# A change to a kernel

A Trainium2 kernel in raw Bass. Each change is traced through the code before it is run; then its result is given, and at the end why.

## The inputs

From the reference program:

~~~python
kernel_name = 'mk_seq_postln_d1_jaxref_r8_19f16a'
~~~

The reference program's inputs, by name, type and shape:

~~~text
L0_attn_x: float32 [8, 1024, 128]
L0_attn_w_q: float32 [128, 128]
L0_attn_b_q: float32 [128]
L0_attn_w_k: float32 [128, 128]
L0_attn_b_k: float32 [128]
L0_attn_w_v: float32 [128, 128]
L0_attn_b_v: float32 [128]
L0_attn_w_out: float32 [128, 128]
L0_attn_b_out: float32 [128]
L0_ffn_Wr: float32 [128, 16]
L0_ffn_br: float32 [16]
L0_ffn_W1: float32 [16, 128, 128]
L0_ffn_b1: float32 [16, 128]
L0_ffn_g1: float32 [16, 128]
L0_ffn_be1: float32 [16, 128]
L0_ffn_W2: float32 [16, 128, 128]
L0_ffn_b2: float32 [16, 128]
~~~

## The kernel

This version passes the check below. Parts that the changes do not touch are left out, as marked.

~~~python
from contextlib import ExitStack
import concourse.bass as bass
from concourse import mybir
F32 = mybir.dt.float32
F32R = mybir.dt.float32r
BF16 = mybir.dt.bfloat16
I32 = mybir.dt.int32
U32 = mybir.dt.uint32
ALU = mybir.AluOpType
ACT = mybir.ActivationFunctionType
AX = mybir.AxisListType
P = 128
EPS = 1e-5
def wait(engine, sem, value):
    if isinstance(value, int) and value <= 0:
        return
    engine.wait_ge(sem, value)
class Chain:
    def __init__(self, engine, sem):
        self.engine, self.sem, self.base, self.steps = engine, sem, 0, 0
    def then(self, instruction):
        instruction.then_inc(self.sem, 1)
        self.steps += 1
    def sync(self, behind=0):
        wait(self.engine, self.sem, self.base + self.steps - behind)
    def enter(self, per_iteration, i):
        self.outer, self.per = self.base + self.steps, per_iteration
        self.base, self.steps = self.outer + i * per_iteration, 0
    def leave(self, iterations):
        assert self.steps == self.per, self.steps
        self.base, self.steps = self.outer + iterations * self.per, 0
# ... lines 32 to 40 left out
def walk_groups(engine, groups, step, lead, tail, enter=None, leave=None):
# ... lines 42 to 53 left out
def post_ln_moe_layer(nc, x, w_q, b_q, w_k, b_k, w_v, b_v, w_out, b_out,
                      w_r, b_r, w_1, b_1, g_1, be_1, w_2, b_2, out):
    NB, S, D = x.shape
    E = w_r.shape[1]
    H = w_1.shape[2]
    N = NB * S
    TILES = S // P
    CHUNK = 4
    CHUNKS = NB * TILES // CHUNK
    CW = CHUNK * P
    KT = S // P
    assert D == P and H == P and TILES == 2 * CHUNK and NB % 2 == 0
    SCALE = float(D) ** -0.5
    REGION = N + P
    ROW = D + 4
# ... lines 69 to 71 left out
    with ExitStack() as ctx, ExitStack() as late:
        def sb(name, shape, dt=F32, stack=None):
            return (stack or ctx).enter_context(nc.sbuf_tensor(name, shape, dt))
        def sem(name):
            return ctx.enter_context(nc.semaphore(name))
        routed = nc.dram_tensor("routed_rows", [E * REGION, ROW], F32).ap()
        chosen = nc.dram_tensor("expert_rows", [2 * N, D], F32).ap()
        x_v = x.rearrange("n (p j) d -> n p j d", p=P)
        out_v = out.rearrange("n (p c j) d -> n c p j d", p=P, c=2)
        chosen_v = chosen.rearrange("(n p c j k) d -> n c p j k d", n=NB, p=P, c=2, k=2)
        ident = sb("ident", [P, P])
# ... lines 83 to 89 left out
        ones = sb("ones", [P, P])
        x1_all = sb("x1_all", [P, CHUNKS, CHUNK, D])
        g_rows = sb("g_rows", [E, 2, H])
        g_cols = sb("g_cols", [P, 2, E])
        minus_half = sb("minus_half", [P, CHUNK])
        region_start = sb("region_start", [P, E])
        pad_row = sb("pad_row", [P, ROW])
        base = sb("base", [P, 2, E])
# ... lines 98 to 103 stand in the diff
        tab = sb("tab", [P, 8, E])
        tab_i = sb("tab_i", [P, E], I32)
        per_tile = sb("per_tile", [P, 2, E])
        per_tile2 = sb("per_tile2", [P, 2, E])
        tile_cols = sb("tile_cols", [P, 4])
        expert_cols = sb("expert_cols", [P, 2, P])
        expert_of_tile = sb("expert_of_tile", [P, 2 * P])
        with ExitStack() as early:
            def sb1(name, shape, dt=F32):
                return sb(name, shape, dt, early)
            w_rows = [sb1(f"w_rows{i}", [P, D]) for i in range(4)]
            wT = sb1("wT", [P, 2, D])
            woutT = sb1("woutT", [P, D])
            wvo = sb1("wvo", [P, D])
            bq = sb1("bq", [P, 1])
            bk = sb1("bk", [P, 1])
            bv = sb1("bv", [P, 1])
            bv_cols = sb1("bv_cols", [P, P])
            bout_bc = sb1("bout_bc", [P, D])
            bvo_bc = sb1("bvo_bc", [P, D])
# ... lines 124 to 129 left out
            x_tok = [sb1(f"x_tok{i}", [P, TILES, D]) for i in range(2)]
            xT = sb1("xT", [P, S])
            qkT_hi = [[sb1(f"{n}T_hi{i}", [P, S], F32R) for n in "qk"] for i in range(2)]
            qkT_lo = [[sb1(f"{n}T_lo{i}", [P, S], F32R) for n in "qk"] for i in range(2)]
# ... lines 134 to 141 left out
            summed = sb1("summed", [P, CHUNK, D])
            x1 = [sb1(f"x1_{i}", [P, CHUNK, ROW]) for i in range(2)]
# ... lines 144 to 158 left out
        def sb2(name, shape, dt=F32):
            return sb(name, shape, dt, late)
# ... lines 161 to 163 left out
        normed = [sb2(f"normed{i}", [P, CHUNK, H]) for i in range(2)]
        actT = [sb2(f"actT{i}", [P, CW]) for i in range(2)]
        row_out = [sb2(f"row_out{i}", [P, CHUNK, D]) for i in range(2)]
        is_second = sb2("is_second", [P, CHUNK])
        dest_f = sb2("dest_f", [P, CHUNK])
        gate_part = sb2("gate_part", [P, 3, CHUNK])
        dest = [sb2(f"dest{i}", [P, CHUNK], U32) for i in range(4)]
# ... lines 171 to 191 stand in the diff
             "mask_ready exp_ready rank_ready rank_taken place_ready pad_ready pad_in "
             "table_pe table_ready pool_const cols_ready").split()]
        x_in = [sem(f"x_in{i}") for i in range(2)]
        res_in = [sem(f"res_in{i}") for i in range(2)]
        scattered = [sem(f"scattered{i}") for i in range(2)]
        x1_kept = sem("x1_kept")
        rows_in = [sem(f"rows_in{i}") for i in range(4)]
        (in_turned, inT_ready, hidden_ready, ev_ready, er_ready, normed_ready, norm_turned,
         actT_ready, result_ready) = [sem(n) for n in (
             "in_turned inT_ready hidden_ready ev_ready er_ready normed_ready norm_turned "
             "actT_ready result_ready").split()]
# ... lines 203 to 212 stand in the diff
        def expert_registers(engine, name, groups):
            return [engine.alloc_register(f"{name}{i}") for i in range(CHUNK * groups)]
        def load_experts(engine, registers, group):
            n = len(registers)
            engine.load(registers, tile_table[0:1, bass.ds(group * CHUNK, n)])
# ... lines 218 to 234 stand in the diff
            sp.dma_start(b2_row[:], b_2.rearrange("(a e) h -> a e h", a=1)).then_inc(expert_in, 16)
            def batch(n, p, load=True):
                for c in range(2):
                    wait(sp, attn_taken, 2 * n + c - 1)
                    sp.dma_start(x_res[c][:], x_v[n][:, CHUNK * c:CHUNK * (c + 1), :]).then_inc(res_in[c], 16)
                if load:
                    wait(sp, proj_filled, 8 * n + 2)
                    sp.dma_start(x_tok[p][:], x_v[n + 2]).then_inc(x_in[p], 16)
# ... lines 243 to 251 left out
            for e0 in range(0, E, 4):
                sp.load(ends, base_i[0:1, e0:e0 + 4])
                for i, r in enumerate(ends):
                    e = e0 + i
                    start = sp.snap(r, min_val=e * REGION, max_val=e * REGION + N)
                    sp.dma_start(routed[bass.ds(start, P), :], pad_row[:]).then_inc(pad_in, 16)
            sp.wait_ge(table_ready, 1)
            sp.wait_ge(pad_in, 16 * E)
            for c in range(2):
                sp.wait_ge(scattered[c], 16 * 2 * CHUNK * (CHUNKS // 2))
            row_registers = [sp.alloc_register(f"row{i}") for i in range(CHUNK)]
            def rows(g):
# ... lines 264 to 266 left out
                wait(sp, in_turned, g.number - 3)
                wait(sp, ev_ready, g.number - 3)
                for t, r in enumerate(row_registers):
                    row = sp.snap(r, min_val=0, max_val=E * REGION - P)
                    sp.dma_start(row_in[g.quarter][:, t, :],
                                 routed[bass.ds(row, P), :]).then_inc(rows_in[g.quarter], 16)
# ... lines 273 to 275 left out
            def pair_rows(n, c):
                wait(sp, pair_mixed, 2 * n + c - 1)
                sp.dma_start(pair[c][:], chosen_v[n][c]).then_inc(pair_in[c], 16)
            def store(n, c):
                sp.wait_ge(final_ready, 2 * n + c + 1)
                sp.dma_start(out_v[n][c], final[c][:]).then_inc(final_out[c], 16)
# ... lines 282 to 292 left out
            for c in range(2):
                sp.wait_ge(final_out[c], 16 * NB)
        @block.gpsimd
        def _(pool):
            def hold():
                pool.sem_inc(pool_held, 1)
            pool.iota(iota_i[:, 0:P], [[1, P]], base=0, channel_multiplier=0).then_inc(iota_done, 1)
            pool.iota(iota_i[:, P:P + 1], [[1, 1]], base=0, channel_multiplier=1).then_inc(iota_done, 1)
            pool.memset(minus_half[:], -0.5).then_inc(pool_const, 1)
            pool.memset(ones_h[:], 1.0).then_inc(pool_const, 1)
            pool.memset(pad_row[:], 0.0).then_inc(pool_const, 1)
            pool.memset(x1[0][:], 0.0).then_inc(pool_const, 1)
            pool.memset(x1[1][:], 0.0).then_inc(pool_const, 1)
            pool.wait_ge(pool_const, 5)
# ... lines 307 to 312 stand in the diff
                for t in range(CHUNK):
                    for s in range(2):
                        pool.indirect_dma_start(
# ... lines 316 to 326 stand in the diff
                if g.within(GROUPS):
                    pool.wait_ge(ev_ready, g.number + 1)
                    wait(pool, normed_ready, g.number - 1)
                    pool.tensor_tensor(rstd[:, g.parity, :], var[:, g.parity, :], minus_half[:],
                                       ALU.pow).then_inc(er_ready, 1)
                g = g.ahead(-2)
                if g.within(GROUPS):
                    pool.wait_ge(result_taken, g.number + 1)
                    hold()
                    for t in range(CHUNK):
                        pool.indirect_dma_start(
                            chosen, bass.IndirectOffsetOnAxis(ap=dest[g.quarter][:, t:t + 1], axis=0),
                            row_out[g.parity][:, t, :], None, bounds_check=2 * N - 1,
                            oob_is_err=False).then_inc(delivered[g.parity], 16)
            walk_groups(pool, GROUPS, expert_step, 0, 2)
            def mix(k, n, c):
                pool.wait_ge(pair_in[c], 16 * (n + 1))
# ... lines 344 to 368 stand in the diff
            pe.wait_ge(ident_ready, 1)
# ... lines 370 to 401 stand in the diff
                wait(pe, probs_ready, s - 1)
                q = slice(j * P, (j + 1) * P)
                for h in range(2):
                    k = slice(h * CW, (h + 1) * CW)
                    mm = three_passes(scores[j % 2][:, h, :], qkT_hi[p][0][:, q], qkT_lo[p][0][:, q],
                                      qkT_hi[p][1][:, k], qkT_lo[p][1][:, k])
                mm.then_inc(scores_ready, 1)
            def turn(s, j):
                pe.wait_ge(probs_ready, s + 1)
                for h in range(2):
                    wait(pe, pT_ready, 2 * (s - 1) + h + 1)
                    for t in range(4):
                        k = 4 * h + t
                        mm = pe.transpose(turned[:, h, t * P:(t + 1) * P],
                                          probs[j % 2][:, k * P:(k + 1) * P], ident[:])
                    mm.then_inc(turned_ready, 1)
            def weigh(C, c, vp, r):
                if r == 0:
                    pe.wait_ge(pT_ready, 8 * (C + 1))
                    wait(pe, attnT_copied, C)
                for k in (2 * r, 2 * r + 1):
                    mm = pe.matmul(value_sum[:], v[vp][:, k, :], pT[c][:, k, :], start=(k == 0), stop=(k == KT - 1))
                if r == 3:
                    mm.then_inc(values_ready, 1)
            def turn_back(C):
                pe.wait_ge(attnT_copied, C + 1)
                for t in range(CHUNK):
                    mm = pe.transpose(work[:, t * P:(t + 1) * P], attnT[:, t * P:(t + 1) * P], ident[:])
                mm.then_inc(attn_ready, 1)
            def turn_x1(C, c):
                pe.wait_ge(x1_ready, C + 1)
                for t in range(CHUNK):
                    mm = pe.transpose(work[:, t * P:(t + 1) * P], x1[c][:, t, 0:D], ident[:])
                mm.then_inc(x1_turned, 1)
            def router(C):
                pe.wait_ge(x1T_ready, C + 1)
                for t in range(CHUNK):
                    mm = pe.matmul(work[:, t * E:(t + 1) * E], x1T[:, t * P:(t + 1) * P], wr_sb[:],
                                   start=True, stop=True)
                mm.then_inc(logits_ready, 1)
            def rank_picks(C):
# ... lines 443 to 445 left out
                for t in range(CHUNK):
                    after = CHUNK - t
                    mm = pe.matmul(work[:, (t + 1) * E:(CHUNK + 1) * E].rearrange("p (t e) -> p t e", t=after),
                                   ones_h[:], picked_h[:, t:t + 1, :].to_broadcast([P, after, E]),
                                   start=False, stop=(t == CHUNK - 1))
                mm.then_inc(rank_ready, 1)
            def route(C, c, r):
                if r == 0 and live(C - 2):
                    turn_back(C - 2)
                if r == 1 and live(C - 3):
                    rank_picks(C - 3)
                if r == 2 and live(C - 2):
                    turn_x1(C - 2, c)
                if r == 3 and live(C - 2):
                    router(C - 2)
            def work_free(C, r):
                if r == 0:
                    wait(pe, logits_taken, C - 2)
                if r == 1:
                    wait(pe, attn_taken, C - 1)
                if r == 2:
                    wait(pe, rank_taken, C - 2)
                if r == 3:
                    wait(pe, x1T_ready, C - 1)
            def batch(n, m, p, score_next=True, project_next=True):
                for j in range(TILES):
# ... lines 472 to 476 left out
                    elif score_next:
                        pe.wait_ge(proj_taken, 8 * (n + 1) + 6)
                        score(s + 1, 1 - p, 0)
                    if project_next:
                        if isinstance(n, int):
                            pe.wait_ge(proj_taken, 8 * (n + 1) + j)
                        work_free(C, r)
                        project(n + 1, m + p, 1 - p, j)
                    if live(C - 1):
                        if r == 0 and c == 1:
                            pe.wait_ge(proj_taken, 8 * (n + 1))
                        weigh(C - 1, 1 - c, (1 - p) if c == 0 else p, r)
                    if project_next:
                        if live(C - 2):
                            pe.wait_ge(proj_taken, 8 * (n + 1) + j + 1)
                    else:
# ... lines 493 to 503 stand in the diff
                batch(2 * i + 2, i + 1, 0)
                batch(2 * i + 3, i + 1, 1)
            batch(NB - 2, NB // 2 - 1, 0)
            batch(NB - 1, NB // 2 - 1, 1, score_next=False, project_next=False)
            for C in (CHUNKS, CHUNKS + 1):
                for r in range(4):
                    if C == CHUNKS:
# ... lines 511 to 514 left out
            rank_picks(CHUNKS - 1)
            pe.wait_ge(cols_ready, 2)
            for i in range(4):
                mm = pe.matmul(work[0:1, i * P:(i + 1) * P], tile_cols[:, i:i + 1], ident[:], start=True, stop=True)
            mm.then_inc(table_pe, 1)
            pe.wait_ge(cols_ready, 4)
            for i in range(2):
                mm = pe.matmul(value_sum[:, i * P:(i + 1) * P], expert_cols[:, i, :], ident[:], start=True, stop=True)
            mm.then_inc(table_pe, 1)
            pe.wait_ge(table_ready, 1)
            registers = expert_registers(pe, "expert", 3)
            def turn_rows(g):
                pe.wait_ge(rows_in[g.quarter], 16 * CHUNK * (g.fours + 1))
                wait(pe, inT_ready, g.number - 1)
                for t in range(CHUNK):
                    mm = pe.transpose(scores[g.parity][:, 0, t * P:(t + 1) * P], row_in[g.quarter][:, t, 0:D], ident[:])
                mm.then_inc(in_turned, 1)
            def first_product(g, experts):
                p = g.parity
                pe.wait_ge(inT_ready, g.number + 1)
                wait(pe, ev_ready, g.number - 1)
                for t in range(CHUNK):
                    mm = pe.matmul(scores[p][:, 1, t * H:(t + 1) * H], inT[p][:, t * P:(t + 1) * P],
                                   w1_sb[:, bass.ds(experts[t], 1), :], start=True, stop=True)
                mm.then_inc(hidden_ready, 1)
            def turn_hidden(g):
                p = g.parity
                pe.wait_ge(normed_ready, g.number + 1)
                for t in range(CHUNK):
                    mm = pe.transpose(turned[:, p, t * P:(t + 1) * P], normed[p][:, t, :], ident[:])
                mm.then_inc(norm_turned, 1)
            def second_bias(g, experts):
                wait(pe, result_taken, g.number - 1)
# ... lines 548 to 551 left out
            def second_product(g, experts):
                pe.wait_ge(actT_ready, g.number + 1)
                dst = (value_sum, work)[g.parity]
                for t in range(CHUNK):
                    mm = pe.matmul(dst[:, t * D:(t + 1) * D], actT[g.parity][:, t * P:(t + 1) * P],
                                   w2_sb[:, bass.ds(experts[t], 1), :], start=False, stop=(t == CHUNK - 1))
                mm.then_inc(result_ready, 1)
# ... lines 559 to 577 left out
                if last.within(GROUPS):
                    second_product(last, experts_last)
            walk_groups(pe, GROUPS, expert_step, 2, 1)
# ... lines 581 to 597 stand in the diff
                wait(act, turned_ready, 2 * (s - 1))
                act.activation(probs[j % 2][:], scores[j % 2][:].rearrange("p a b -> p (a b)"), ACT.Exp,
                               bias=minus_max[:, j % 2:j % 2 + 1],
                               accum_out=total[:, zp * TILES + j:zp * TILES + j + 1]).then_inc(probs_ready, 1)
            def take_turned(s, C, c, r):
                if r == 0:
                    wait(act, values_ready, C - 1)
                for h in range(2):
                    act.wait_ge(turned_ready, 2 * s + h + 1)
                    act.copy(pT[c][:, 4 * h:4 * h + 4, r * P:(r + 1) * P],
                             turned[:, h, :].rearrange("p (k q) -> p k q", k=4)).then_inc(pT_ready, 1)
            def copy_values(C):
# ... lines 610 to 625 stand in the diff
                for j in range(TILES):
                    c, r = j // CHUNK, j % CHUNK
                    s, C = TILES * n + j, 2 * n + c
                    take_turned(s, C, c, r)
                    if project_next:
                        project(n + 1, 1 - p, j)
                    if j < TILES - 1:
# ... lines 633 to 639 stand in the diff
            batch(0, 0)
            batch(1, 1)
            with act.Fori(0, BATCH_LOOPS) as i:
                batch(2 * i + 2, 0)
                batch(2 * i + 3, 1)
            batch(NB - 2, 0)
# ... lines 646 to 653 stand in the diff
            def take_rows(g):
                act.wait_ge(in_turned, g.number + 1)
                wait(act, hidden_ready, g.number - 1)
                act.copy(inT[g.parity][:], scores[g.parity][:, 0, :]).then_inc(inT_ready, 1)
            def gelu(g, experts):
                p = g.parity
                act.wait_ge(norm_turned, g.number + 1)
                for t in range(CHUNK):
                    a = act.activation(actT[p][:, t * P:(t + 1) * P], turned[:, p, t * P:(t + 1) * P], ACT.Gelu,
                                       bias=g_cols[:, 1, bass.ds(experts[t], 1)],
                                       scale=g_cols[:, 0, bass.ds(experts[t], 1)])
                a.then_inc(actT_ready, 1)
            def weigh_results(g):
# ... lines 667 to 672 left out
                for t in range(CHUNK):
                    a = act.activation(row_out[p][:, t, :], src[:, t * D:(t + 1) * D], ACT.Copy,
                                       scale=gate[g.quarter][:, t:t + 1])
                a.then_inc(result_taken, 1)
            def expert_step(g):
# ... lines 678 to 680 left out
                if last.within(GROUPS):
                    gelu(last, load_experts(act, registers, last.number))
# ... lines 683 to 700 stand in the diff
            then, sync = chain.then, chain.sync
            def hold():
                dve.sem_inc(dve_held, 1)
            dve.wait_ge(iota_done, 2)
# ... lines 705 to 708 left out
            dve.tensor_scalar(ident[:], column[:], partition[:, 0:1], None, ALU.is_equal).then_inc(ident_ready, 1)
            then(dve.tensor_scalar(before[:], column[:], partition[:, 0:1], None, ALU.is_gt))
            then(dve.memset(ones[:], 1.0))
            then(dve.memset(picked_h[:], 0.0))
            then(dve.tensor_scalar(region_start[:], expert_ids[:], float(REGION), None, ALU.mult))
            sync()
            then(dve.tensor_copy(base[:, 0, :], region_start[:]))
            for c in range(2):
# ... lines 717 to 753 stand in the diff
                dve.wait_ge(scores_ready, s + 1)
                dve.tensor_reduce(minus_max[:, j % 2:j % 2 + 1], scores[j % 2][:], AX.XY, ALU.max,
                                  negate=True).then_inc(max_ready, 1)
            def attention_rows(C, c, zp, k):
# ... lines 758 to 769 left out
                for t in range(CHUNK):
                    then(dve.bn_stats(stats[:, 0, t, :], summed[:, t, :]))
                sync()
                hold()
# ... lines 774 to 779 stand in the diff
                dve.wait_ge(logits_ready, C + 1)
                dve.tensor_tensor(logits[:], work[:, 0:CHUNK * E].rearrange("p (t e) -> p t e", t=CHUNK),
                                  br_bc[:].rearrange("p (a e) -> p a e", a=1).to_broadcast([P, CHUNK, E]),
                                  ALU.add).then_inc(logits_taken, 1)
                dve.wait_ge(logits_taken, C + 1)
                hold()
# ... lines 786 to 804 left out
                dve.tensor_tensor(picked_h[:, 0:CHUNK, :], picked[:, 0], picked[:, 1], ALU.add).then_inc(mask_ready, 1)
            def take_ranks(C, c):
                dve.wait_ge(rank_ready, C + 1)
                then(dve.tensor_tensor(base[:, 1 - c, :], base[:, c, :], work[:, CHUNK * E:(CHUNK + 1) * E], ALU.add))
                dve.tensor_tensor(rank[:], work[:, 0:CHUNK * E].rearrange("p (t e) -> p t e", t=CHUNK),
                                  base[:, c:c + 1, :].to_broadcast([P, CHUNK, E]), ALU.add).then_inc(rank_taken, 1)
            def place_rows(C, c):
# ... lines 812 to 829 left out
                sync(behind=1)
                then(dve.tensor_scalar(gate_sum[:, 2, :], gate_sum[:, 2, :], 1e-9, None, ALU.max))
                then(dve.tensor_scalar(row_ids[:, c, :], row_ids[:, c, :], 2.0 * S, None, ALU.add))
                sync(behind=1)
                then(dve.reciprocal(gate_sum[:, 3, :], gate_sum[:, 2, :]))
                sync()
# ... lines 836 to 848 stand in the diff
                if r == 1 and live(C - 2):
# ... lines 850 to 858 stand in the diff
                for j in range(TILES):
                    c, r = j // CHUNK, j % CHUNK
# ... lines 861 to 863 left out
                        maximum(s + 1, j + 1)
                    elif score_next:
# ... lines 866 to 879 stand in the diff
            batch(NB - 2, 0)
            batch(NB - 1, 1, score_next=False, project_next=False)
# ... lines 882 to 888 stand in the diff
            sync()
            end = base[:, 0, :]
            dve.tensor_copy(base_i[:], end).then_inc(pad_ready, 1)
            count, count_i = tab[:, 0, :], tab_i
            then(dve.tensor_tensor(count, end, region_start[:], ALU.subtract))
            sync()
            then(dve.tensor_scalar(count, count, float(P - 1), None, ALU.add))
# ... lines 896 to 937 left out
            for i in range(2):
                dve.tensor_scalar(expert_cols[:, i, :], ones[:], tile_cols[:, i:i + 1], None,
                                  ALU.mult).then_inc(cols_ready, 1)
            dve.wait_ge(table_pe, 1)
            dve.tensor_copy(tile_table[:], work[0:1, :]).then_inc(table_ready, 1)
            dve.wait_ge(table_pe, 2)
            then(dve.tensor_copy(expert_of_tile[:], value_sum[:, 0:2 * P]))
            dve.wait_ge(table_ready, 1)
            sync()
            registers = expert_registers(dve, "expert", 1)
            def hidden_rows(g, experts):
                p, q = g.parity, g.quarter
                dve.wait_ge(hidden_ready, g.number + 1)
                wait(dve, normed_ready, g.number - 1)
                for t in range(CHUNK):
                    then(dve.tensor_tensor(hidden[p][:, t, :], scores[p][:, 1, t * H:(t + 1) * H],
                                           b1_bc[:, bass.ds(experts[t], 1), :].rearrange("p a h -> p (a h)"), ALU.add))
# ... lines 955 to 974 left out
                dve.tensor_scalar(var[:, p, :], mean_var[:, p, :, 1], EPS, None, ALU.add).then_inc(ev_ready, 1)
                sync()
                dve.tensor_tensor(gate[q][:], gate_part[:, 0, :], gate_part[:, 2, :], ALU.add).then_inc(gate_ready, 1)
            def norm_rows(g):
                p = g.parity
                dve.wait_ge(er_ready, g.number + 1)
                wait(dve, norm_turned, g.number - 1)
# ... lines 982 to 990 left out
                if g.within(GROUPS):
                    hidden_rows(g, experts)
# ... lines 993 to 1020 stand in the diff
def kernel(**inputs):
    import numpy as _np
# ... lines 1023 to 1036 left out
~~~

## The check

Each version is built for the chip and then run in the instruction-level simulator with its race detector on. The run must end, and the outputs must be finite and agree with the reference within bounds. A version can fail by a data race, a semaphore race, a deadlock, NaN or inf, wrong values, a read of memory that it has not written, or a refusal by the build. The simulator fills memory that was never written with NaN and refuses most reads of bytes that still belong to an earlier tile.

## Change 1, to the kernel above

~~~diff
--- before.py
+++ after.py
@@ -98,6 +98,8 @@
         base_i = sb("base_i", [P, E], I32)
         tile_table = sb("tile_table", [1, 4 * P], I32)
         var = sb("var", [P, 2, CHUNK])
+        minus_mean = sb("minus_mean", [P, 2, CHUNK])
+        shift = sb("shift", [P, 2, CHUNK])
         rstd = sb("rstd", [P, 2, CHUNK])
         stats = sb("stats", [P, 2, CHUNK, 6])
         mean_var = sb("mean_var", [P, 2, CHUNK, 2])
@@ -171,21 +173,18 @@
         gate = [sb2(f"gate{i}", [P, CHUNK]) for i in range(4)]
         pair = [sb2(f"pair{i}", [P, CHUNK, 2, D]) for i in range(2)]
         mixed = [sb2(f"mixed{i}", [P, CHUNK, D]) for i in range(2)]
-        total_row = [sb2(f"total_row{i}", [P, CHUNK, D]) for i in range(2)]
-        shift = sb2("shift", [P, 2, CHUNK])
-        minus_mean = sb2("minus_mean", [P, 2, CHUNK])
         final = [sb2(f"final{i}", [P, CHUNK, D]) for i in range(2)]
         scores = [ctx.enter_context(nc.psum_tensor(f"scores{i}", [P, 2, 512], F32)) for i in range(2)]
         turned = ctx.enter_context(nc.psum_tensor("turned", [P, 2, 512], F32))
         value_sum = ctx.enter_context(nc.psum_tensor("value_sum", [P, 512], F32))
         work = ctx.enter_context(nc.psum_tensor("work", [P, 512], F32))
-        (weights_in, consts_in, expert_in, iota_done, ident_ready, setup_pe, setup_dve,
+        (weights_in, consts_in, expert_in, gains_in, iota_done, ident_ready, setup_pe, setup_dve,
          proj_filled, proj_split, proj_taken, scores_ready, max_ready, probs_ready, turned_ready,
          pT_ready, values_ready, attnT_copied, attn_ready, attn_taken,
          var_ready, rstd_ready, x1_ready, x1_turned, x1T_ready, logits_ready, logits_taken,
          mask_ready, exp_ready, rank_ready, rank_taken, place_ready, pad_ready, pad_in,
          table_pe, table_ready, pool_const, cols_ready) = [sem(n) for n in (
-             "weights_in consts_in expert_in iota_done ident_ready setup_pe setup_dve "
+             "weights_in consts_in expert_in gains_in iota_done ident_ready setup_pe setup_dve "
              "proj_filled proj_split proj_taken scores_ready max_ready probs_ready turned_ready "
              "pT_ready values_ready attnT_copied attn_ready attn_taken "
              "var_ready rstd_ready x1_ready x1_turned x1T_ready logits_ready logits_taken "
@@ -203,10 +202,16 @@
         result_taken, gate_ready = sem("result_taken"), sem("gate_ready")
         delivered = [sem(f"delivered{i}") for i in range(2)]
         pair_in = [sem(f"pair_in{i}") for i in range(2)]
-        pair_mixed, fv_ready, fr_ready, final_ready = [sem(n) for n in "pair_mixed fv_ready fr_ready final_ready".split()]
+        pair_mixed, fv_ready, fr_ready, shift_ready, final_ready = [
+            sem(n) for n in "pair_mixed fv_ready fr_ready shift_ready final_ready".split()]
         final_out = [sem(f"final_out{i}") for i in range(2)]
         dve_chain, dve_held, pool_held = sem("dve_chain"), sem("dve_held"), sem("pool_held")
         BATCH_LOOPS = (NB - 4) // 2
+        def projection_bank(n, j):
+            if isinstance(n, int) and n == 0:
+                return (turned[:, 0, :], turned[:, 1, :], scores[0][:, 0, :], scores[0][:, 1, :],
+                        scores[1][:, 0, :], scores[1][:, 1, :])[j % 6]
+            return work
         def live(chunk):
             return not isinstance(chunk, int) or chunk >= 0
         block = ctx.enter_context(nc.Block())
@@ -218,17 +223,17 @@
             return [engine.snap(r, min_val=0, max_val=E - 1) for r in registers]
         @block.sync
         def _(sp):
-            sp.dma_start(x_tok[0][:], x_v[0]).then_inc(x_in[0], 16)
             for i, w in enumerate((w_q, w_k, w_v, w_out)):
                 sp.dma_start(w_rows[i][:], w).then_inc(weights_in, 16)
+            sp.dma_start(x_tok[0][:], x_v[0]).then_inc(x_in[0], 16)
             for dst, b in ((bq, b_q), (bk, b_k), (bv, b_v)):
                 sp.dma_start(dst[:], b.rearrange("(d a) -> d a", a=1)).then_inc(consts_in, 16)
             sp.dma_start(bout_bc[:], b_out.rearrange("(a d) -> a d", a=1).to_broadcast([P, D])).then_inc(consts_in, 16)
             sp.dma_start(wr_sb[:], w_r).then_inc(consts_in, 16)
             sp.dma_start(br_bc[:], b_r.rearrange("(a d) -> a d", a=1).to_broadcast([P, E])).then_inc(consts_in, 16)
+            sp.dma_start(g_rows[:, 0, :], g_1).then_inc(gains_in, 16)
+            sp.dma_start(g_rows[:, 1, :], be_1).then_inc(gains_in, 16)
             sp.dma_start(x_tok[1][:], x_v[1]).then_inc(x_in[1], 16)
-            sp.dma_start(g_rows[:, 0, :], g_1).then_inc(expert_in, 16)
-            sp.dma_start(g_rows[:, 1, :], be_1).then_inc(expert_in, 16)
             sp.dma_start(w1_sb[:], w_1.rearrange("e i h -> i e h")).then_inc(expert_in, 16)
             sp.dma_start(w2_sb[:], w_2.rearrange("e i h -> i e h")).then_inc(expert_in, 16)
             sp.dma_start(b1_bc[:], b_1.rearrange("(a e) h -> a e h", a=1).to_broadcast([P, E, H])).then_inc(expert_in, 16)
@@ -307,6 +312,12 @@
             def scale(C):
                 pool.wait_ge(var_ready, C + 1)
                 pool.tensor_tensor(rstd[:, 0, :], var[:, 0, :], minus_half[:], ALU.pow).then_inc(rstd_ready, 1)
+                pool.wait_ge(rstd_ready, 2 * C + 1)
+                pool.tensor_tensor(shift[:, 0, :], minus_mean[:, 0, :], rstd[:, 0, :], ALU.mult).then_inc(rstd_ready, 1)
+            def keep(C, c):
+                pool.wait_ge(x1_ready, C + 1)
+                pool.tensor_copy(x1_all[:, bass.ds(C, 1), :, :].rearrange("p a t d -> p (a t) d"),
+                                 x1[c][:, :, 0:D]).then_inc(x1_kept, 1)
             def scatter(C, c):
                 pool.wait_ge(place_ready, C + 1)
                 hold()
@@ -316,11 +327,14 @@
                             routed, bass.IndirectOffsetOnAxis(ap=place[c][:, s, t:t + 1], axis=0),
                             x1[c][:, t, :], None).then_inc(scattered[c], 16)
             scale(0)
+            keep(0, 0)
             with pool.Fori(0, CHUNKS // 2 - 1) as i:
                 for c in range(2):
                     scale(2 * i + c + 1)
+                    keep(2 * i + c + 1, 1 - c)
                     scatter(2 * i + c, c)
             scale(CHUNKS - 1)
+            keep(CHUNKS - 1, 1)
             scatter(CHUNKS - 2, 0)
             scatter(CHUNKS - 1, 1)
             def expert_step(g):
@@ -344,25 +358,20 @@
                 wait(pool, fv_ready, k - 1)
                 pool.tensor_tensor(mixed[c][:], pair[c][:, :, 0, :], pair[c][:, :, 1, :],
                                    ALU.add).then_inc(pair_mixed, 1)
-            def scale(k, c):
+            def final_scale(k, c):
                 pool.wait_ge(fv_ready, k + 1)
                 wait(pool, final_ready, k - 1)
                 pool.tensor_tensor(rstd[:, c, :], var[:, c, :], minus_half[:], ALU.pow).then_inc(fr_ready, 1)
-                pool.wait_ge(fr_ready, 2 * k + 1)
-                pool.tensor_tensor(shift[:, c, :], minus_mean[:, c, :], rstd[:, c, :],
-                                   ALU.mult).then_inc(fr_ready, 1)
-            def pair_of_chunks(n):
-                mix(2 * n + 1, n, 1)
-                scale(2 * n, 0)
-                mix(2 * n + 2, n + 1, 0)
-                scale(2 * n + 1, 1)
-            mix(0, 0, 0)
-            pair_of_chunks(0)
+            for k in range(4):
+                mix(k, k // 2, k % 2)
+                if k >= 2:
+                    final_scale(k - 2, k % 2)
             with pool.Fori(0, NB - 2) as i:
-                pair_of_chunks(i + 1)
-            mix(2 * NB - 1, NB - 1, 1)
-            scale(2 * NB - 2, 0)
-            scale(2 * NB - 1, 1)
+                for c in range(2):
+                    mix(2 * i + 4 + c, i + 2, c)
+                    final_scale(2 * i + 2 + c, c)
+            for c in range(2):
+                final_scale(2 * NB - 2 + c, c)
         @block.tensor
         def _(pe):
             pe.wait_ge(weights_in, 64)
@@ -370,32 +379,37 @@
             for i, src in enumerate((0, 1, 3)):
                 mm = pe.transpose(work[:, i * P:(i + 1) * P], w_rows[src][:], ident[:])
             mm.then_inc(setup_pe, 1)
-            pe.wait_ge(setup_dve, 1)
-            pe.matmul(value_sum[:, 0:D], w_rows[2][:], woutT[:], start=True, stop=True)
-            pe.matmul(value_sum[:, D:2 * D], bv_cols[:], woutT[:], start=True, stop=True)
-            pe.wait_ge(expert_in, 96)
-            for i in range(2):
-                mm = pe.transpose(value_sum[:, 2 * D + i * E:2 * D + (i + 1) * E], g_rows[:, i, :], ident[0:E, 0:E])
-            mm.then_inc(setup_pe, 1)
-            pe.wait_ge(setup_dve, 4)
+            def values_setup():
+                pe.wait_ge(setup_dve, 2)
+                pe.matmul(value_sum[:, 0:D], w_rows[2][:], woutT[:], start=True, stop=True)
+                pe.matmul(value_sum[:, D:2 * D], bv_cols[:], woutT[:], start=True, stop=True)
+                pe.wait_ge(gains_in, 32)
+                for i in range(2):
+                    mm = pe.transpose(value_sum[:, 2 * D + i * E:2 * D + (i + 1) * E], g_rows[:, i, :],
+                                      ident[0:E, 0:E])
+                mm.then_inc(setup_pe, 1)
+                pe.wait_ge(setup_dve, 5)
             def three_passes(dst, a_hi, a_lo, b_hi, b_lo, start=True, stop=True):
                 pe.matmul(dst, a_hi, b_hi, start=start, stop=False)
                 pe.matmul(dst, a_hi, b_lo, start=False, stop=False)
                 return pe.matmul(dst, a_lo, b_hi, start=False, stop=stop)
             def project(n, m, p, j):
+                bank = projection_bank(n, j)
                 h = j % 2
                 cols = slice(h * CW, (h + 1) * CW)
                 if j < 2:
                     pe.wait_ge(x_in[p], 16 * (m + 1))
                     for t in range(CHUNK):
-                        mm = pe.transpose(work[:, t * P:(t + 1) * P], x_tok[p][:, h * CHUNK + t, :], ident[:])
+                        mm = pe.transpose(bank[:, t * P:(t + 1) * P], x_tok[p][:, h * CHUNK + t, :], ident[:])
                 elif j < 6:
                     k = (j - 2) // 2
                     pe.wait_ge(proj_taken, 8 * n + 2)
-                    mm = pe.matmul(work[:], wT[:, k, :], xT[:, cols], start=True, stop=True)
+                    if isinstance(n, int) and n == 0:
+                        pe.wait_ge(setup_dve, 1)
+                    mm = pe.matmul(bank[:], wT[:, k, :], xT[:, cols], start=True, stop=True)
                 else:
                     for t in range(CHUNK):
-                        mm = pe.matmul(work[:, t * D:(t + 1) * D],
+                        mm = pe.matmul(bank[:, t * D:(t + 1) * D],
                                        xT[:, h * CW + t * P:h * CW + (t + 1) * P], wvo[:], start=True, stop=True)
                 mm.then_inc(proj_filled, 1)
             def score(s, p, j):
@@ -493,11 +507,12 @@
                         work_free(C, r)
                     route(C, c, r)
             for j in range(TILES):
-                if j:
-                    pe.wait_ge(proj_taken, j)
+                if j == 6:
+                    values_setup()
                 project(0, 0, 0, j)
+            pe.wait_ge(proj_taken, 6)
+            score(0, 0, 0)
             pe.wait_ge(proj_taken, 8)
-            score(0, 0, 0)
             batch(0, 0, 0)
             batch(1, 0, 1)
             with pe.Fori(0, BATCH_LOOPS) as i:
@@ -581,17 +596,18 @@
         @block.scalar
         def _(act):
             act.preload_act_table(ACT.Exp)
-            act.wait_ge(setup_dve, 4)
             def project(n, p, j):
-                h = j % 2
+                h, bank = j % 2, projection_bank(n, j)
                 cols = slice(h * CW, (h + 1) * CW)
                 if j < 6:
                     act.wait_ge(proj_filled, 8 * n + j + 1)
                 if j < 2:
-                    act.copy(xT[:, cols], work[:]).then_inc(proj_taken, 1)
+                    act.copy(xT[:, cols], bank[:]).then_inc(proj_taken, 1)
                 elif j < 6:
                     k = (j - 2) // 2
-                    act.activation(qkT_hi[p][k][:, cols], work[:], ACT.Identity,
+                    if isinstance(n, int) and n == 0:
+                        act.wait_ge(setup_dve, 2)
+                    act.activation(qkT_hi[p][k][:, cols], bank[:], ACT.Identity,
                                    bias=(bq, bk)[k][:, 0:1]).then_inc(proj_split, 1)
             def exponent(s, j, zp):
                 act.wait_ge(max_ready, s + 1)
@@ -610,16 +626,23 @@
                 act.wait_ge(values_ready, C + 1)
                 wait(act, attn_ready, C)
                 act.copy(attnT[:], value_sum[:]).then_inc(attnT_copied, 1)
-            def route(C, c, r):
+            def normalise(C, c, k):
+                act.wait_ge(rstd_ready, 2 * C + 2)
+                wait(act, scattered[c], 16 * 2 * CHUNK * k)
+                for t in range(CHUNK):
+                    a = act.activation(x1[c][:, t, 0:D], summed[:, t, :], ACT.Identity,
+                                       bias=shift[:, 0, t:t + 1], scale=rstd[:, 0, t:t + 1])
+                a.then_inc(x1_ready, 1)
+            def route(C, c, r, k):
                 if r == 1 and live(C - 3):
                     act.wait_ge(mask_ready, C - 2)
                     act.activation(expd[:], shifted[:], ACT.Exp).then_inc(exp_ready, 1)
+                if r == 1 and live(C - 2) and k is not None:
+                    normalise(C - 2, c, k)
                 if r == 2 and live(C - 2):
                     act.wait_ge(x1_turned, C - 1)
                     wait(act, logits_ready, C - 2)
                     act.copy(x1T[:], work[:]).then_inc(x1T_ready, 1)
-                    act.copy(x1_all[:, bass.ds(C - 2, 1), :, :].rearrange("p a t d -> p (a t) d"),
-                             x1[c][:, :, 0:D]).then_inc(x1_kept, 1)
                 if r == 3 and live(C - 1) and (not isinstance(C, int) or C <= CHUNKS):
                     copy_values(C - 1)
             def batch(n, p, score_next=True, project_next=True):
@@ -633,7 +656,7 @@
                         exponent(s + 1, j + 1, p)
                     elif score_next:
                         exponent(s + 1, 0, 1 - p)
-                    route(C, c, r)
+                    route(C, c, r, n - 1)
             for j in range(TILES):
                 project(0, 0, j)
             exponent(0, 0, 0)
@@ -646,8 +669,8 @@
             batch(NB - 1, 1, score_next=False, project_next=False)
             for C in (CHUNKS, CHUNKS + 1):
                 for r in range(4):
-                    route(C, C % 2, r)
-            route(CHUNKS + 2, 0, 1)
+                    route(C, C % 2, r, NB - 1)
+            route(CHUNKS + 2, 0, 1, None)
             act.preload_act_table(ACT.Gelu)
             act.wait_ge(table_ready, 1)
             registers = expert_registers(act, "expert", 1)
@@ -683,18 +706,18 @@
                 if g.ahead(2).within(GROUPS):
                     take_rows(g.ahead(2))
             walk_groups(act, GROUPS, expert_step, 2, 2)
-            def normalise(k, n, c):
-                act.wait_ge(fr_ready, 2 * k + 2)
+            def final_rows(k, n, c):
+                act.wait_ge(shift_ready, k + 1)
                 wait(act, final_out[c], 16 * n)
                 for t in range(CHUNK):
-                    a = act.activation(final[c][:, t, :], total_row[c][:, t, :], ACT.Identity,
-                                       bias=shift[:, c, t:t + 1], scale=rstd[:, c, t:t + 1])
+                    a = act.activation(final[c][:, t, :], x1_all[:, bass.ds(k, 1), t, :].rearrange("p a d -> p (a d)"),
+                                       ACT.Identity, bias=shift[:, c, t:t + 1], scale=rstd[:, c, t:t + 1])
                 a.then_inc(final_ready, 1)
             for c in range(2):
-                normalise(c, 0, c)
+                final_rows(c, 0, c)
             with act.Fori(0, NB - 1) as i:
                 for c in range(2):
-                    normalise(2 * i + 2 + c, i + 1, c)
+                    final_rows(2 * i + 2 + c, i + 1, c)
         @block.vector
         def _(dve):
             chain = Chain(dve, dve_chain)
@@ -717,37 +740,36 @@
                 for t in range(CHUNK):
                     then(dve.tensor_scalar(row_ids[:, c, t:t + 1], partition[:], 2.0 * TILES,
                                            2.0 * (CHUNK * c + t), ALU.mult, ALU.add))
-            dve.wait_ge(pool_const, 5)
-            then(dve.memset(pad_row[:, D:D + 1], 2.0 * N))
-            then(dve.memset(pad_row[:, D + 1:D + 2], -1.0))
-            dve.wait_ge(consts_in, 96)
-            then(dve.tensor_scalar(bq[:], bq[:], SCALE, None, ALU.mult))
-            then(dve.tensor_scalar(bv_cols[:], ones[:], bv[:, 0:1], None, ALU.mult))
+            sync()
             dve.wait_ge(setup_pe, 1)
             then(dve.tensor_scalar(wT[:, 0, :], work[:, 0:D], SCALE, None, ALU.mult))
             then(dve.tensor_copy(wT[:, 1, :], work[:, D:2 * D]))
             dve.tensor_copy(woutT[:], work[:, 2 * D:3 * D]).then_inc(setup_dve, 1)
-            dve.wait_ge(setup_pe, 2)
-            dve.tensor_copy(wvo[:], value_sum[:, 0:D]).then_inc(setup_dve, 1)
-            dve.tensor_tensor(bvo_bc[:], value_sum[:, D:2 * D], bout_bc[:], ALU.add).then_inc(setup_dve, 1)
-            dve.tensor_copy(g_cols[:], value_sum[:, 2 * D:2 * D + 2 * E].rearrange("p (a e) -> p a e", a=2))\
-                .then_inc(setup_dve, 1)
-            dve.wait_ge(setup_dve, 4)
-            sync()
+            dve.wait_ge(consts_in, 96)
+            then(dve.tensor_scalar(bq[:], bq[:], SCALE, None, ALU.mult))
+            dve.tensor_scalar(bv_cols[:], ones[:], bv[:, 0:1], None, ALU.mult).then_inc(setup_dve, 1)
+            sync()
+            def take_values_setup():
+                dve.wait_ge(setup_pe, 2)
+                dve.tensor_copy(wvo[:], value_sum[:, 0:D]).then_inc(setup_dve, 1)
+                dve.tensor_tensor(bvo_bc[:], value_sum[:, D:2 * D], bout_bc[:], ALU.add).then_inc(setup_dve, 1)
+                dve.tensor_copy(g_cols[:], value_sum[:, 2 * D:2 * D + 2 * E].rearrange("p (a e) -> p a e", a=2))\
+                    .then_inc(setup_dve, 1)
+                dve.wait_ge(setup_dve, 5)
             def project(n, p, j):
-                h = j % 2
+                h, bank = j % 2, projection_bank(n, j)
                 cols = slice(h * CW, (h + 1) * CW)
                 if 2 <= j < 6:
                     k = (j - 2) // 2
                     dve.wait_ge(proj_split, 4 * n + j - 1)
-                    dve.scalar_tensor_tensor(out=qkT_lo[p][k][:, cols], in0=work[:], scalar=(bq, bk)[k][:, 0:1],
+                    dve.scalar_tensor_tensor(out=qkT_lo[p][k][:, cols], in0=bank[:], scalar=(bq, bk)[k][:, 0:1],
                                              in1=qkT_hi[p][k][:, cols].bitcast(F32), op0=ALU.add,
                                              op1=ALU.subtract).then_inc(proj_taken, 1)
                 elif j >= 6:
                     dve.wait_ge(proj_filled, 8 * n + j + 1)
                     wait(dve, values_ready, 2 * (n - 2) + 2)
                     dve.tensor_tensor(v[p][:, h * CHUNK:(h + 1) * CHUNK, :],
-                                      work[:].rearrange("p (t d) -> p t d", t=CHUNK),
+                                      bank[:].rearrange("p (t d) -> p t d", t=CHUNK),
                                       bvo_bc[:].rearrange("p (a d) -> p a d", a=1).to_broadcast([P, CHUNK, D]),
                                       ALU.add).then_inc(proj_taken, 1)
             def maximum(s, j):
@@ -774,6 +796,7 @@
                 for t in range(CHUNK):
                     then(dve.bn_aggr(mean_var[:, 0, t, :], stats[:, 0, t, :]))
                 sync()
+                then(dve.tensor_scalar(minus_mean[:, 0, :], mean_var[:, 0, :, 0], -1.0, None, ALU.mult))
                 dve.tensor_scalar(var[:, 0, :], mean_var[:, 0, :, 1], EPS, None, ALU.add)\
                     .then_inc(var_ready, 1)
             def pick_experts(C, c):
@@ -836,13 +859,6 @@
                 dve.tensor_tensor(x1[c][:, :, D + 2:D + 4], gate_p[:],
                                   gate_sum[:, 3, :].rearrange("p (t a) -> p t a", a=1).to_broadcast([P, CHUNK, 2]),
                                   ALU.mult).then_inc(place_ready, 1)
-            def normalise(C, c, k):
-                dve.wait_ge(rstd_ready, C + 1)
-                wait(dve, scattered[c], 16 * 2 * CHUNK * k)
-                for t in range(CHUNK):
-                    a = dve.tensor_scalar(x1[c][:, t, 0:D], summed[:, t, :], mean_var[:, 0, t, 0:1],
-                                          rstd[:, 0, t:t + 1], ALU.subtract, ALU.mult)
-                a.then_inc(x1_ready, 1)
             def route_before(C, c, r, zp, k):
                 if r == 0 and live(C - 3):
                     pick_experts(C - 3, 1 - c)
@@ -850,9 +866,7 @@
                     attention_rows(C - 2, c, zp, k)
                 if r == 2 and live(C - 3):
                     take_ranks(C - 3, 1 - c)
-            def route_after(C, c, r, k):
-                if r == 1 and live(C - 2):
-                    normalise(C - 2, c, k)
+            def route_after(C, c, r):
                 if r == 2 and live(C - 3):
                     place_rows(C - 3, 1 - c)
             def batch(n, p, score_next=True, project_next=True):
@@ -866,14 +880,19 @@
                         maximum(s + 1, 0)
                     if project_next:
                         project(n + 1, 1 - p, j)
-                    route_after(C, c, r, n - 1)
+                    route_after(C, c, r)
             for j in range(TILES):
+                if j == 6:
+                    take_values_setup()
                 project(0, 0, j)
             maximum(0, 0)
+            dve.wait_ge(pool_const, 5)
+            then(dve.memset(pad_row[:, D:D + 1], 2.0 * N))
+            then(dve.memset(pad_row[:, D + 1:D + 2], -1.0))
             batch(0, 0)
             batch(1, 1)
             with dve.Fori(0, BATCH_LOOPS) as i:
-                chain.enter(4 * 36, i)
+                chain.enter(4 * 37, i)
                 batch(2 * i + 2, 0)
                 batch(2 * i + 3, 1)
             chain.leave(BATCH_LOOPS)
@@ -882,7 +901,7 @@
             for C in (CHUNKS, CHUNKS + 1):
                 for r in range(4):
                     route_before(C, C % 2, r, 1, NB - 1)
-                    route_after(C, C % 2, r, NB - 1)
+                    route_after(C, C % 2, r)
             pick_experts(CHUNKS - 1, 1)
             take_ranks(CHUNKS - 1, 1)
             place_rows(CHUNKS - 1, 1)
@@ -993,28 +1012,42 @@
             per_step = 3 * CHUNK + 6
             walk_groups(dve, GROUPS, expert_step, 0, 1,
                         enter=lambda i: chain.enter(4 * per_step, i), leave=chain.leave)
+            def final_rows(k):
+                return x1_all[:, bass.ds(k, 1), :, :].rearrange("p a t d -> p (a t) d")
             def final_statistics(k, c):
                 dve.wait_ge(pair_mixed, k + 1)
+                then(dve.tensor_tensor(final_rows(k), mixed[c][:], final_rows(k), ALU.add))
+                sync()
+                hold()
+                rows = final_rows(k)
+                for t in range(CHUNK):
+                    then(dve.bn_stats(stats[:, c, t, :], rows[:, t, :]))
+                sync()
+                hold()
+                for t in range(CHUNK):
+                    then(dve.bn_aggr(mean_var[:, c, t, :], stats[:, c, t, :]))
+                wait(dve, fr_ready, k - 1)
+                sync()
+                dve.tensor_scalar(var[:, c, :], mean_var[:, c, :, 1], EPS, None, ALU.add).then_inc(fv_ready, 1)
+                wait(dve, shift_ready, k - 1)
+                then(dve.tensor_scalar(minus_mean[:, c, :], mean_var[:, c, :, 0], -1.0, None, ALU.mult))
+            def final_shift(k, c):
+                dve.wait_ge(fr_ready, k + 1)
                 wait(dve, final_ready, k - 1)
-                residual = x1_all[:, bass.ds(k, 1), :, :].rearrange("p a t d -> p (a t) d")
-                then(dve.tensor_tensor(total_row[c][:], mixed[c][:], residual, ALU.add))
-                sync()
-                for t in range(CHUNK):
-                    then(dve.bn_stats(stats[:, c, t, :], total_row[c][:, t, :]))
-                sync()
-                hold()
-                for t in range(CHUNK):
-                    then(dve.bn_aggr(mean_var[:, c, t, :], stats[:, c, t, :]))
-                sync()
-                then(dve.tensor_scalar(minus_mean[:, c, :], mean_var[:, c, :, 0], -1.0, None, ALU.mult))
-                dve.tensor_scalar(var[:, c, :], mean_var[:, c, :, 1], EPS, None, ALU.add).then_inc(fv_ready, 1)
-            for c in range(2):
-                final_statistics(c, c)
-            with dve.Fori(0, NB - 1) as i:
+                sync(behind=0)
+                dve.tensor_tensor(shift[:, c, :], minus_mean[:, c, :], rstd[:, c, :], ALU.mult).then_inc(shift_ready, 1)
+            for k in range(4):
+                if k >= 2:
+                    final_shift(k - 2, k % 2)
+                final_statistics(k, k % 2)
+            with dve.Fori(0, NB - 2) as i:
                 chain.enter(2 * (2 * CHUNK + 2), i)
                 for c in range(2):
-                    final_statistics(2 * i + 2 + c, c)
-            chain.leave(NB - 1)
+                    final_shift(2 * i + 2 + c, c)
+                    final_statistics(2 * i + 4 + c, c)
+            chain.leave(NB - 2)
+            for c in range(2):
+                final_shift(2 * NB - 2 + c, c)
 _INS = ["L0_attn_x", "L0_attn_w_q", "L0_attn_b_q", "L0_attn_w_k", "L0_attn_b_k", "L0_attn_w_v", "L0_attn_b_v",
         "L0_attn_w_out", "L0_attn_b_out", "L0_ffn_Wr", "L0_ffn_br", "L0_ffn_W1", "L0_ffn_b1", "L0_ffn_g1",
         "L0_ffn_be1", "L0_ffn_W2", "L0_ffn_b2"]
~~~

### Trace

1. The hunks, in order.
   - Buffers: `minus_mean` and `shift` move to the long-lived stack (32 bytes a partition each). `total_row` goes.
   - Semaphores: `gains_in` and `shift_ready` are new. `projection_bank` spreads batch 0's projections over `turned`, `scores[0]` and `scores[1]`.
   - sync: weights load first. The `g_rows` DMAs move from `expert_in` to `gains_in`.
   - gpsimd: `scale` adds a `shift` product, so `rstd_ready` counts two per chunk. `keep` copies `x1` to `x1_all`. The final loop is `mix` plus `final_scale`.
   - tensor: setup becomes `values_setup`, run before j=6. `expert_in, 96` is replaced by `gains_in, 32`. `score(0, 0, 0)` moves to `proj_taken` 6.
   - scalar: it takes over `normalise`. `final_rows` reads `x1_all`.
   - vector: setup is split, `minus_mean` joins the attention statistics (36 becomes 37), and the final sums go into `x1_all` in place, with `final_shift`.

2. Setup counts. `setup_dve` is 1 after `woutT`, 2 after `bv_cols`, and 3, 4, 5 in `take_values_setup`. PE waits for 1 before reading `wT`; VectorE's queue is strict FIFO and the two `wT` writes precede `woutT`. `values_setup` waits for 2, and ACT waits for 2 before reading `bq`. VectorE's own read of scaled `bq` has the `sync()` after `bv_cols`; `bk` has `consts_in, 96`, which is six DMAs of 16. `values_setup` waits for 5, produced after `setup_pe` reaches 2, which PE increments first. No cycle.

3. Does the removed `pool_const` wait expose a reader? It stands after `maximum(0, 0)`, before `batch(0, 0)`. `ones_h` is first read in `rank_picks`, behind VectorE's mask work. ACT writes `x1` only after `rstd_ready`, which Pool increments after its own `pool_const, 5`. Covered.

4. Batch 0 banks. j=0..5 use turned 0, turned 1, scores[0] 0/1, scores[1] 0/1; j=6 and 7 reuse the two halves of `turned`. j=2 waited for `proj_taken` 2, so ACT has emptied both halves. `score(0, 0, 0)` writes `scores[0]` after `proj_taken` 6, meaning the lo parts of j=2..5 are done. `batch(0, 0, 0)` follows `proj_taken` 8. `work` was emptied by `setup_dve` 1. Clean.

5. ACT's `normalise`: can VectorE overwrite `summed` under it? At chunk index C, `pick_experts(C - 3)` runs at r=0 and waits `logits_ready` C-2. That needs PE's router, hence `x1T_ready`, `x1_turned`, and `x1_ready` of C-3. `attention_rows(C - 2)` comes at r=1, so ACT's previous read is over. `rstd`, `shift` and `minus_mean` in slot 0 follow the same path.
   For C=0: Pool's pow makes `rstd_ready` 1, Pool waits 1, `shift` makes 2, and ACT waits 2. For C=1: 3, then 4. For C=CHUNKS-1 the total is 2*CHUNKS. `minus_mean` precedes `var` on VectorE, whose increment Pool awaits.

6. `keep(C)` reads `x1[c]`, and ACT rewrites that slot at C+2. Pool issues `keep(C)` before the pow of C+1 and C+2. ACT waits for `rstd_ready` 2(C+2)+2. Consecutive Pool instructions are no barrier between cores, but each core does its share in order and completion takes all eight cores, so the later count means `keep(C)` is finished. Its partitions are its own. Pool's sequence `scale(C+1)`, `keep(C+1)`, `scatter(C)` needs ACT's r=1 work and then VectorE's r=2 work; no cycle appears. `x1_kept` still ends at CHUNKS.

7. Chain totals. Attention gains one `then`, and the removed `normalise` had none: 36 to 37. A final step has 1+4+4+1 = 10, and two give 20 = `2 * (2 * CHUNK + 2)`. Both agree.

8. Final phase. k=0..3 are unrolled; `Fori(0, NB - 2)` covers statistics 4..2NB-1 and shifts 2..2NB-3, and the tail covers the last two.
   At k=2, `final_shift(0)` waits `fr_ready` 1, then `sync` covers `minus_mean`. `final_statistics(2)` waits `fr_ready` 1 before `var` and `shift_ready` 1 before `minus_mean`. Pool's `final_scale(2)` waits `final_ready` 1, so ACT has read `rstd` and `shift`. ACT reads `x1_all` after `shift_ready`, later than the in-place sum. Each chunk has its own `x1_all` row, so nothing overwrites it. No fault here.

9. Now the removed `pe.wait_ge(expert_in, 96)`. Formerly `expert_in` had six DMAs: the two gains, `w1_sb`, `w2_sb`, `b1_bc`, `b2_row`; 6*16 = 96. That wait covered all six for PE, and VectorE inherited the order through `setup_pe` 2. Now `gains_in, 32` covers only the two `g_rows` DMAs, and `expert_in` ends at 64. Does any printed line wait on it? `first_product` waits only `inT_ready` and `ev_ready` before reading `w1_sb`. `second_product` waits `actT_ready` before `w2_sb`. `hidden_rows` waits `hidden_ready` and `normed_ready` before reading `b1_bc`. None waits on `expert_in`, and no added line does.

10. Could another chain order those loads? PE does wait for later sync-queue DMAs, for example `rows_in`. The Trainium skill's DMA page says completion is not FIFO per issuing engine, and that only the full semaphore count shows data landed. So a later DMA on the queue that uses fewer engines does not show that all of `w1_sb` has landed. Long elapsed time is not an order either.

11. The left-out lines of `second_bias`, PE's `expert_step` and sync lines 243-251 might hold a wait. They are unchanged: a surviving wait for 96 would never be met, since the total is now 64, while a wait for 64 would have been short of the old total. Neither is guessed at; on the printed lines no wait on `expert_in` orders the reads.

12. Weighing: the setup, bank, normalise and final hand-offs all close. What remains is the dropped cover for the expert weights. On the printed lines the first read with no wait on `expert_in` is PE's `w1_sb` read in `first_product`, then `b1_bc` in `hidden_rows`, then `w2_sb`. The values would probably have arrived in time, so the numbers need not be wrong, but no wait on `expert_in` orders the DMA write with the read. The forecast is a data race on the expert weights; a hang is the lesser possibility, if an unseen wait for 96 remains.

Verdict before the run: it fails with a data race (chance of passing: 17 in 100).

### Result

The version failed with a semaphore race.

~~~text
SemaphoreRace: The program ends on core 0 but no engine of the core is ordered after these semaphore increments. Wait for each on core 0 before the program ends (a plain Pool drain also waits for Pool's own DMAs):
  semaphore $102 expert_in: SP (I-69) (incremented it to 64)
~~~

## Trying a fix

Step 9 found it: `gains_in, 32` replaced PE's only printed cover for `expert_in`. Semaphore $102 is that one, and I-69 on SP brings it to 64, unawaited. PE must wait for 64 before the expert products; `hidden_ready` then orders VectorE's `b1_bc` read.

~~~diff
--- before.py
+++ after.py
@@ -538,4 +538,5 @@
             mm.then_inc(table_pe, 1)
             pe.wait_ge(table_ready, 1)
+            pe.wait_ge(expert_in, 64)
             registers = expert_registers(pe, "expert", 3)
             def turn_rows(g):
~~~

Four DMAs of 16 give exactly 64, so the wait can be met and counts every increment. It stands before all PE expert products, and VectorE reads `b1_bc` only after `hidden_ready`. The early setup keeps its short wait on `gains_in`. The failing run reached the end check, so a hang elsewhere is unlikely. The remaining risk is another end-of-program or data race behind the reported one, for instance around `x1_kept`, on which no printed line waits. Chance of passing: 87 in 100.

The patched version passed the check.

The patched version passed, so the four `expert_in` increments now have a waiter; it was not run on a chip. The patch cures the fault and keeps the early `gains_in, 32`. It gives up any overlap of `turn_rows` with unfinished expert loads. "PE must wait for 64" is too strong: a VectorE wait before the `tile_table` copy would reach PE through `table_ready`. The `x1_kept` risk was a guess at left-out lines; no race showed.

## Why change 1 failed

The rule that decides the case comes from the message: some engine of the core has to be ordered after every DMA's semaphore increment before the program ends. Before the change six DMAs made 96. PE's wait covered them all, and VectorE was ordered behind PE by `dve.wait_ge(setup_pe, 2)`.

The Trainium skill's DMA page says only the full count shows that data has landed, and that completion is not FIFO per issuing engine. Not run on a chip.

The trace in hindsight. Steps 9 to 11 reached the cause: the dropped `expert_in` wait and the total of 64. Step 12 chose the wrong class. It ranked "a data race on the expert weights" first and assumed without checking that the read is what gets reported. Step 9 had already shown that no printed line waits on `expert_in`; that leaves the increment to 64 unobserved at the end, a fault in the semaphore itself and independent of how late the reads come. The end-of-program rule is the checker's own, though sp's closing `sp.wait_ge(final_out[c], 16 * NB)` shows the kernel collecting its last DMAs that way.

Step 12's hang did not occur: the message shows the program ending. Step 3 does not name `pad_row`, which also relies on `pool_const`; the moved wait still stands before VectorE's writes to it, so the conclusion stands.

On the printed lines the reads that step 12 names have no wait on `expert_in` either, but the message names no data race, so the run does not confirm one. In the patched version PE's one wait orders its own reads, and `hidden_ready` carries that order to VectorE's read of `b1_bc`.

To carry over. When a change splits a DMA semaphore in two and moves the wait to the new name, list who still waits on the old one for its new full total: with no waiter, and no engine otherwise ordered after its increments, this checker reports them as a semaphore race. The readers lose the order that the old wait gave, so check whether anything else orders them.
